# A change to a kernel

A Trainium2 kernel in Tile. Each change is traced through the code before it is run; then its result is given, and at the end why.

## The inputs

From the reference program:

~~~python
kernel_name = 'mk_prb_d1_jaxref_r4_db5d02'
~~~

The reference program's inputs, by name, type and shape:

~~~text
L0_attn_x: float32 [2, 2048, 256]
L0_attn_time_decay: float32 [256]
L0_attn_time_mix_k: float32 [1, 1, 256]
L0_attn_time_mix_v: float32 [1, 1, 256]
L0_attn_time_mix_r: float32 [1, 1, 256]
L0_attn_Wk: float32 [256, 256]
L0_attn_Wv: float32 [256, 256]
L0_attn_Wr: float32 [256, 256]
L0_attn_Wo: float32 [256, 256]
L0_attn_ln_g: float32 [256]
L0_attn_ln_b: float32 [256]
L0_ffn_W1: float32 [8, 256, 1024]
L0_ffn_b1: float32 [8, 1024]
L0_ffn_W2: float32 [8, 1024, 256]
L0_ffn_b2: float32 [8, 256]
L0_ffn_Wr: float32 [256, 8]
L0_ffn_br: float32 [8]
~~~

## The kernel

This version passes the check below. Lines that stand in the diff are not repeated here, as marked.

~~~python
from contextlib import ExitStack
import concourse.bass as bass
import concourse.tile as tile
from concourse import mybir
from concourse.bass import ts
from concourse.masks import make_identity
from concourse._compat import with_exitstack
F32 = mybir.dt.float32
BF16 = mybir.dt.bfloat16
F16 = mybir.dt.float16
I32 = mybir.dt.int32
AF = mybir.ActivationFunctionType
ALU = mybir.AluOpType
AX = mybir.AxisListType
PSUM = bass.MemoryType.PSUM
DRAM = bass.MemoryType.DRAM
SP = mybir.EngineType.SP
LN_EPS = 1e-5
DEN_EPS = 1e-8
FLT_MAX = 3.4028234663852886e38
@with_exitstack
def rwkv_moe_block(
    ctx: ExitStack,
    tc: tile.TileContext,
    x: bass.AP,
    time_decay: bass.AP,
    time_mix_k: bass.AP,
    time_mix_v: bass.AP,
    time_mix_r: bass.AP,
    wkT: bass.AP,
    wvT: bass.AP,
    wrT: bass.AP,
    woT: bass.AP,
    ln_g: bass.AP,
    ln_b: bass.AP,
    w1: bass.AP,
    b1: bass.AP,
    w2: bass.AP,
    b2: bass.AP,
    w_router: bass.AP,
    b_router: bass.AP,
    out: bass.AP,
):
    nc = tc.nc
    P = 128
    B, T, C = x.shape
    E, _, H = w1.shape
    K = 2
    NC = C // P
    NH = H // P
    TB = 512
    NS = TB // P
    NTOK = B * T
    NB = NTOK // TB
    BPS = T // TB
    NT = NTOK // P
    NU = K * NT + E - 1
    NSING = E + 1
    NPAIR = (NU - NSING) // 2
    assert 2 * NPAIR + NSING == NU
    NW = NPAIR + NSING
# ... lines 62 to 77 stand in the diff
    ps_t = ctx.enter_context(tc.tile_pool(name="ps_t", bufs=2, space=PSUM))
    table = dram.tile([NTOK, ROW], F32, name="table")
# ... lines 80 to 88 stand in the diff
    def load_x(b):
        t = rpool.tile([P, NS, C], F32, tag="x", bufs=NB - 1, name=f"x_{b}")
        if b:
            nc.sync.dma_start(t, x_t[:, ts(b, NS), :])
        else:
            for i in range(NS):
                nc.sync.dma_start(t[:, i, :], x_t[:, i, :])
        xts.append(t)
    load_x(0)
    NV = 6
    n_rows = E * NH + NV * NC
    rows = rpool.tile([n_rows, P], F32, bufs=1, name="rows")
    vectors = (
        time_decay,
        time_mix_k.rearrange("a b c -> (a b c)"),
        time_mix_v.rearrange("a b c -> (a b c)"),
        time_mix_r.rearrange("a b c -> (a b c)"),
        ln_g,
        ln_b,
    )
    nc.sync.dma_start(rows[0 : E * NH, :], b1.rearrange("e (c p) -> (e c) p", p=P))
# ... lines 110 to 123 stand in the diff
    wk_sb, wv_sb, wrr_sb, wo_sb = attn_w
    ident = const.tile([P, P], F32, name="ident")
    make_identity(nc, ident)
    upper = const.tile([P, P], BF16, name="upper")
    nc.gpsimd.memset(upper, 1.0)
    nc.gpsimd.affine_select(
        out=upper, in_=upper, compare_op=ALU.is_gt, fill=0.0, base=0,
        pattern=[[1, P]], channel_multiplier=-1,
    )
    power = rout.tile([P, HT], F32, name="power")
# ... lines 134 to 140 stand in the diff
    nc.vector.memset(ones, 1.0)
    restart = rout.tile([P, E, NT], F32, name="restart")
    nc.vector.memset(restart, 1.0)
    nc.vector.memset(restart[:, :, 0:1], 0.0)
    restart3 = rout.tile([P, 3, E], F32, name="restart3")
    nc.vector.memset(restart3, 1.0)
    nc.vector.memset(restart3[:, :, 0:1], 0.0)
    def count(nm, n, dtype=F32, base=0, step=1, chan=0, pool=rout):
        t = pool.tile([P, n], dtype, name=nm)
        nc.gpsimd.iota(
            t, [[step, n]], base=base, channel_multiplier=chan,
            allow_small_or_imprecise_dtypes=True,
        )
# ... lines 154 to 162 stand in the diff
    lo_iota, hi_iota = ramp("lo_iota", P), ramp("hi_iota", NU)
    e_iota = count("e_iota", E)
    k_iota = count("k_iota", KMAX)
    s_iota = count("s_iota", NSING, base=NSING - 1, step=-1)
    u_iota = count("u_iota", NSING, base=2 * NPAIR)
    token = count("token", NT, F32, base=-NTOK // 2, step=P, chan=1)
    rest_row = rout.tile([P, NU], F32, name="rest_row")
    nc.gpsimd.iota(
        rest_row[:, 0 : NU - 1].rearrange("p (a b) -> p a b", b=2), [[0, NU // 2], [P, 2]],
        base=NTOK, channel_multiplier=1, allow_small_or_imprecise_dtypes=True,
    )
    nc.gpsimd.iota(
        rest_row[:, NU - 1 : NU], [[0, 1]], base=NTOK, channel_multiplier=1,
        allow_small_or_imprecise_dtypes=True,
    )
    less = rout.tile([P, NU], F32, name="less")
    nc.gpsimd.tensor_scalar(less, rest_row, float(-NTOK // 2), 0.0, ALU.add, ALU.add)
# ... lines 180 to 222 stand in the diff
                nc.scalar.activation(x2[:, t, :], xt[:, t, :], AF.Identity, bias=m, scale=r)
        nc.sync.dma_start(table_t[:, ts(b, NS), 0:C], x2)
    x2Ts = [None] * NB
# ... lines 226 to 233 stand in the diff
            nc.gpsimd.tensor_copy(xaT[:, :, 0:1], xaTs[b - 1][:, :, TB : TB + 1])
        for c in range(NC):
            tp = ps_t.tile([P, TB], F32, tag="pt", name=f"tp_{b}_{c}")
            for t in range(NS):
                nc.tensor.transpose(tp[:, ts(t, P)], x2[:, t, ts(c, P)], ident)
            nc.scalar.copy(x2T[:, c, :], tp)
            nc.scalar.activation(
                xaT[:, c, 1 : TB + 1], tp, AF.Identity, bias=vec(5, c), scale=vec(4, c)
# ... lines 242 to 290 stand in the diff
    def be(ap):
# ... lines 292 to 321 stand in the diff
    nc.vector.tensor_copy(cols, colp)
    b1cols = dram.tile([E, P, NH], F32, name="b1cols")
# ... lines 324 to 375 stand in the diff
    )
# ... lines 377 to 394 stand in the diff
    nc.tensor.matmul(pre[:, 1, :], ones, hot_flat, start=True, stop=True)
    diff = rt("diff", (P, NT))
    nc.gpsimd.tensor_tensor(diff, m2, m1, ALU.subtract)
    e2 = rt("e2", (P, NT))
# ... lines 399 to 404 stand in the diff
    nc.vector.tensor_tensor_scan(
        cum_flat, restart.rearrange("p e t -> p (e t)"), pre[:, 1, :], 0.0, ALU.mult, ALU.add
    )
    ni = rt("ni", (P, 3, E), I32)
    nc.vector.tensor_copy(ni[:, 0, :], cum[:, :, NT - 1])
    rank = rt("rank", (P, E, NT))
    rank_flat = rank.rearrange("p e t -> p (e t)")
    nc.vector.tensor_tensor(rank_flat, cum_flat, pre[:, 1, :], ALU.subtract)
    nc.vector.tensor_scalar(ni[:, 1, :], ni[:, 0, :], 8, None, ALU.logical_shift_right)
    nc.vector.tensor_scalar(ni[:, 2, :], ni[:, 0, :], 2 * P - 1, None, ALU.bitwise_and)
    nc.vector.tensor_tensor(rank_flat, rank_flat, pre[:, 0, :], ALU.add)
    fhs = rt("fhs", (P, 3, E))
    rem = rt("rem", (P, E))
    nc.vector.tensor_copy(fhs[:, 0, :], ni[:, 1, :])
    nc.vector.tensor_copy(rem, ni[:, 2, :])
    g1 = rt("g1", (P, NT))
    nc.vector.reciprocal(g1, tot)
    nc.vector.tensor_scalar(fhs[:, 1, :], rem, float(P + 1), None, ALU.is_ge)
    nc.vector.scalar_tensor_tensor(
        fhs[:, 2, :], rem, 1.0, fhs[:, 1, :], ALU.is_ge, ALU.subtract
    )
    fcum = rt("fcum", (P, 3, E))
    nc.vector.tensor_tensor_scan(
        fcum.rearrange("p a e -> p (a e)"), restart3.rearrange("p a e -> p (a e)"),
        fhs.rearrange("p a e -> p (a e)"), 0.0, ALU.mult, ALU.add,
    )
    fbef = rt("fbef", (P, 3, E))
    nc.vector.tensor_tensor(fbef, fcum, fhs, ALU.subtract)
    full = fcum[:, 0, E - 1 : E]
    base_h = rt("base_h", (P, E))
    nc.vector.tensor_scalar(base_h, fbef[:, 1, :], full, float(2 * P), ALU.add, ALU.mult)
    base_s = rt("base_s", (P, E))
    nc.vector.tensor_scalar(
        base_s, fbef[:, 2, :], float(-P), float(P * (NU - 1)), ALU.mult, ALU.add
    )
    base_f = rt("base_f", (P, E))
    nc.vector.tensor_scalar(base_f, fbef[:, 0, :], float(2 * P), None, ALU.mult)
    thr = rt("thr", (P, E))
    nc.vector.tensor_scalar(thr, fhs[:, 0, :], float(2 * P), None, ALU.mult)
    nc.vector.tensor_tensor(base_h, base_h, base_s, ALU.subtract)
    nc.vector.tensor_tensor(base_h, base_h, fhs[:, 1, :], ALU.mult)
    nc.vector.tensor_tensor(base_h, base_h, base_s, ALU.add)
    delta = rt("delta", (P, E))
    nc.vector.scalar_tensor_tensor(
        delta, fcum[:, 0, :], float(-2 * P), base_h, ALU.mult, ALU.add
    )
    pos = rt("pos", (P, E, NT))
    nc.vector.tensor_tensor(pos, rank, be(thr), ALU.is_ge)
# ... lines 453 to 459 stand in the diff
    nc.gpsimd.tensor_tensor(r1, hot1, bt(g1), ALU.mult)
    nc.gpsimd.tensor_tensor(r2, hot2, bt(g2), ALU.mult)
    rw = rt("rw", (P, NT, 2 * E))
    nc.gpsimd.tensor_tensor(rw[:, :, 0:E], r2, r1, ALU.add)
    nc.gpsimd.tensor_copy(rw[:, :, E : 2 * E], bt(sd2))
    nc.sync.dma_start(table_t[:, :, C:ROW], rw)
    posk = rt("posk", (P, K, NT))
    for k, h in enumerate((hot1, hot2)):
        at = rt(f"at{k}", tag=("score", "rest")[k])
        nc.vector.tensor_tensor(at, pos.rearrange("p e t -> p t e"), h, ALU.mult)
        nc.vector.tensor_reduce(posk[:, k, :], at, AX.X, ALU.add)
    posi = rt("posi", (P, K * NT), I32)
    nc.vector.tensor_copy(posi, posk.rearrange("p k t -> p (k t)"))
    half = rt("half", (P, 2, K * NT), I32)
    nc.vector.tensor_scalar(half[:, 0, :], posi, P - 1, None, ALU.bitwise_and)
    nc.vector.tensor_scalar(half[:, 1, :], posi, 7, None, ALU.logical_shift_right)
    lohi = rt("lohi", (P, 2, K * NT), F16)
    nc.vector.tensor_copy(lohi, half)
    lo, hi = lohi[:, 0, :], lohi[:, 1, :]
    whose_i = const.tile([P, NW], I32, name="whose_i")
    mine = const.tile([P, NW, E], F32, name="mine")
    def holds(nm, places, limits):
        n, k = places.shape[1], limits.shape[1]
        c = rt(f"{nm}_c", (P, n, k))
        nc.vector.tensor_tensor(
            c, places.unsqueeze(2).to_broadcast([P, n, k]),
            limits.unsqueeze(1).to_broadcast([P, n, k]), ALU.is_ge,
        )
        r = rt(f"{nm}_r", (P, n))
        nc.vector.tensor_reduce(r, c, AX.X, ALU.add)
        return r
    def experts_of_places():
        limits = rt("limits", (P, 2, E))
        nc.vector.tensor_copy(limits[:, 0, :], fcum[:, 0, :])
        nc.vector.tensor_scalar(limits[:, 1, :], fcum[:, 1, :], full, None, ALU.add)
        by_pair = holds("by_pair", k_iota, limits.rearrange("p a e -> p (a e)"))
        by_single = holds("by_single", s_iota, fcum[:, 2, :])
        after = rt("after", (P, KMAX))
        nc.vector.tensor_scalar(after, k_iota, full, float(-E), ALU.is_ge, ALU.mult)
        nc.vector.tensor_tensor(by_pair, by_pair, after, ALU.add)
        whose = rt("whose", (P, NW))
        nc.vector.tensor_copy(whose[:, 0:NPAIR], by_pair[:, 0:NPAIR])
        split = rt("split", (P, NSING))
        used = rt("used", (P, 1))
        nc.vector.tensor_scalar(used, limits[:, 1, E - 1 : E], 2.0, None, ALU.mult)
        nc.vector.tensor_scalar(split, u_iota, used, None, ALU.is_lt)
        n = KMAX - NPAIR
        part = rt("part", (P, 2 * n))
        nc.vector.tensor_copy(
            part.rearrange("p (a b) -> p a b", b=2),
            by_pair[:, NPAIR:KMAX].unsqueeze(2).to_broadcast([P, n, 2]),
        )
        part = part[:, 0:NSING]
        nc.vector.tensor_tensor(part, part, by_single, ALU.subtract)
        nc.vector.tensor_tensor(part, part, split, ALU.mult)
        nc.vector.tensor_tensor(whose[:, NPAIR:NW], part, by_single, ALU.add)
        nc.vector.tensor_scalar_min(whose, whose, float(E - 1))
        nc.vector.tensor_copy(whose_i, whose)
        nc.vector.tensor_tensor(
            mine, whose.unsqueeze(2).to_broadcast([P, NW, E]),
# ... lines 520 to 555 stand in the diff
    nc.vector.tensor_tensor(empty, invs[:, 0, :], less, ALU.mult)
    row = rt("row", (P, NU))
    nc.vector.tensor_tensor(row, invs[:, 1, :], empty, ALU.subtract)
    into = const.tile([P, NU], I32, name="into")
# ... lines 560 to 582 stand in the diff
        if o == 0:
            zs[b] = a1.tile([P, NC, TB], F32, tag="z", name=f"z_{b}")
        d, n = before[o]
        er = kvr[b][:, 2, o, :]
        dn = a1.tile([P, TB], F32, tag="dn", name=f"dn_{b}_{o}")
        nc.vector.tensor_scalar(dn, d, DEN_EPS, None, ALU.add)
        nc.vector.scalar_tensor_tensor(dn, er, 1.0, dn, ALU.add, ALU.mult)
        nc.vector.reciprocal(dn, dn)
        nc.vector.tensor_tensor(zs[b][:, o, :], n, dn, ALU.mult)
    def attended(b):
        z = zs[b]
        o_sb = a1.tile([P, NS, C], F32, tag="o_sb", name=f"o_sb_{b}")
        for t in range(NS):
            op = ps_a.tile([P, C], F32, tag="pa", name=f"op_{b}_{t}")
            for c in range(NC):
                nc.tensor.matmul(
                    op, z[:, c, ts(t, P)], wo_sb[:, c, :], start=(c == 0), stop=(c == NC - 1)
                )
            nc.scalar.copy(o_sb[:, t, :], op)
        return o_sb
    seq = []
    for i in range(NSING):
        seq += [NPAIR - 1 - i, NPAIR + i]
    SW = len(seq)
    seq += list(range(NPAIR - NSING - 1, -1, -1))
    assert len(seq) == NW and seq[SW] < NFULL
# ... lines 609 to 631 stand in the diff
        rows_of[s] = []
        for i, u in enumerate(units(seq[s])):
            g = gpool.tile([P, ROW], F32, tag=f"xg{i}", name=f"xg_{s}_{i}")
            nc.gpsimd.indirect_dma_start(
                out=g, out_offset=None, in_=table,
                in_offset=bass.IndirectOffsetOnAxis(ap=frm[:, u : u + 1], axis=0),
                bounds_check=NTOK - 1,
            )
            rows_of[s].append(g)
    def unnorm(s):
        if s >= NW:
            return
        gates[s] = []
        for i, g in enumerate(rows_of[s]):
            nc.vector.tensor_scalar(
                g[:, 0:C], g[:, 0:C], g[:, C + E : C + E + 1], None, ALU.mult
            )
        for i, g in enumerate(rows_of[s]):
            gm = small.tile([P, E], F32, tag=f"gm{i}", name=f"gm_{s}_{i}")
            nc.vector.tensor_tensor(gm, g[:, C : C + E], mine[:, seq[s], :], ALU.mult)
            gate = small.tile([P, 1], F32, tag=f"gate{i}", bufs=3, name=f"gate_{s}_{i}")
            nc.vector.tensor_reduce(gate, gm, AX.X, ALU.add)
            gates[s].append(gate)
    def turn(s):
        if s >= NW:
            return
        n = len(rows_of[s]) * P
        xp = ps_t.tile([P, NC, n], F32, tag="pt", name=f"xp_{s}")
        for i, g in enumerate(rows_of[s]):
            for c in range(NC):
                nc.tensor.transpose(xp[:, c, ts(i, P)], g[:, ts(c, P)], ident)
# ... lines 663 to 669 stand in the diff
        for j in range(NH):
            hp = ps_h.tile([P, n], F32, tag="ph", name=f"hp_{s}_{j}")
            for c in range(NC):
                nc.tensor.matmul(
                    hp, w1_sb[:, c, ts(j, P)], xT[:, c, :], start=(c == 0), stop=(c == NC - 1)
                )
            h = hpool.tile([P, 2 * P], F32, tag="h", name=f"h_{s}_{j}")
            nc.scalar.activation(h[:, 0:n], hp, AF.Relu, bias=b1_sb[:, j : j + 1])
# ... lines 678 to 684 stand in the diff
            nc.tensor.matmul(
                yp, hs[j][:, ts(i, P)], w2_sb[:, j, :], start=(j == 0), stop=(j == NH - 1)
            )
        y = gpool.tile([P, C], F32, tag="y", bufs=5, name=f"y_{s}_{i}")
        nc.vector.tensor_tensor(y, yp, b2_sb, ALU.add)
        nc.vector.tensor_scalar(y, y, gates[s][i], None, ALU.mult)
        to, last = (acc, NTOK + 2 * P - 1) if s < SW else (out_rows, NTOK - 1)
        return nc.gpsimd.indirect_dma_start(
            out=to, out_offset=bass.IndirectOffsetOnAxis(ap=into[:, u : u + 1], axis=0),
            in_=y, in_offset=None, bounds_check=last, compute_op=ALU.add,
# ... lines 695 to 709 stand in the diff
        if o == 0 and 1 <= b <= NB:
            o_sb = attended(b - 1)
            nc.gpsimd.dma_start(acc_t[:, ts(b - 1, NS), :], o_sb, accum_op=ALU.add)
        if b < NB:
            scans(b, o)
# ... lines 715 to 725 stand in the diff
                adds[1].ins, adds[0].ins.name,
# ... lines 727 to 738 stand in the diff
_INS = [
    _P + "x", _P + "time_decay", _P + "time_mix_k", _P + "time_mix_v", _P + "time_mix_r",
    _P + "Wk", _P + "Wv", _P + "Wr", _P + "Wo", _P + "ln_g", _P + "ln_b",
    _F + "W1", _F + "b1", _F + "W2", _F + "b2", _F + "Wr", _F + "br",
]
_TRANSPOSED = {_P + "Wk", _P + "Wv", _P + "Wr", _P + "Wo"}
def kernel(**inputs):
    import numpy as _np
    import concourse.bacc as _bacc
    import concourse.tile as _tile
    from concourse import mybir as _mybir
    from concourse.bass_utils import run_bass_kernel_spmd as _run
    nc = _bacc.Bacc("TRN2", target_bir_lowering=False, num_devices=1)
    arrays, args = {}, []
    for name in _INS:
        a = _np.asarray(inputs[name])
        a = _np.ascontiguousarray(a.T if name in _TRANSPOSED else a)
        arrays[f"in_{name}_dram"] = a
        args.append(
            nc.dram_tensor(
                f"in_{name}_dram", a.shape, _mybir.dt.from_np(a.dtype), kind="ExternalInput"
            ).ap()
        )
    shape = _np.asarray(inputs[_P + "x"]).shape
    o = nc.dram_tensor("out_0_dram", shape, _mybir.dt.float32, kind="ExternalOutput").ap()
    with _tile.TileContext(nc) as tc:
        rwkv_moe_block(tc, *args, o)
    r = _run(nc, [arrays], core_ids=[0])
    return r.results[0]["out_0_dram"]
~~~

## The check

Each version is built for the chip and then run in the instruction-level simulator with its race detector on. The run must end, and the outputs must be finite and agree with the reference within bounds. A version can fail by a data race, a semaphore race, a deadlock, NaN or inf, wrong values, a read of memory that it has not written, or a refusal by the build. The simulator fills memory that was never written with NaN and refuses most reads of bytes that still belong to an earlier tile. Tile gives a tile its slot at its first write; tiles of one tag take their slots in the order in which the code first writes them, while other ready work may be reordered; a deadlock over slots is found when the kernel is built.

## Change 1, to the kernel above

~~~diff
--- before.py
+++ after.py
@@ -62,16 +62,15 @@
     KMAX = (NU + 1) // 2
     NFULL = -((E * (2 * P - 1) - K * NTOK) // (2 * P))
     ROW = C + 2 * E
-    HEAD = 3
     HT = NT // 2
+    EW = 32
     x_rows = x.rearrange("b t d -> (b t) d")
     x_t = x.rearrange("b (n p) d -> p (b n) d", p=P)
     out_rows = out.rearrange("b t d -> (b t) d")
     const = ctx.enter_context(tc.tile_pool(name="const", bufs=1))
     dram = ctx.enter_context(tc.tile_pool(name="dram", bufs=1, space=DRAM))
     small = ctx.enter_context(tc.tile_pool(name="small", bufs=2))
-    kvr_pool = ctx.enter_context(tc.tile_pool(name="kvr", bufs=HEAD))
-    mixes = ctx.enter_context(tc.tile_pool(name="mixes", bufs=3))
+    kvr_pool = ctx.enter_context(tc.tile_pool(name="kvr", bufs=NB // 2))
     ps_h = ctx.enter_context(tc.tile_pool(name="ps_h", bufs=2, space=PSUM))
     ps_y = ctx.enter_context(tc.tile_pool(name="ps_y", bufs=2, space=PSUM))
     ps_a = ctx.enter_context(tc.tile_pool(name="ps_a", bufs=2, space=PSUM))
@@ -80,9 +79,11 @@
     acc = dram.tile([NTOK + 2 * P, C], F32, name="acc")
     table_t = table.rearrange("(n p) r -> p n r", p=P)
     acc_t = acc[0:NTOK, :].rearrange("(n p) d -> p n d", p=P)
+    projecting = ctx.enter_context(ExitStack())
+    mixes = projecting.enter_context(tc.tile_pool(name="mixes", bufs=6))
     routing = ctx.enter_context(ExitStack())
+    xa_pool = routing.enter_context(tc.tile_pool(name="xa", bufs=1))
     rout = routing.enter_context(tc.tile_pool(name="rout", bufs=1))
-    hmix = routing.enter_context(tc.tile_pool(name="hmix", bufs=6))
     fronts = routing.enter_context(ExitStack())
     rpool = fronts.enter_context(tc.tile_pool(name="rpool", bufs=2, side="right"))
     xts = []
@@ -110,14 +111,15 @@
     for i, v in enumerate(vectors):
         r0 = E * NH + i * NC
         nc.sync.dma_start(rows[r0 : r0 + NC, :], v.rearrange("(c p) -> c p", p=P))
-    wr_sb = const.tile([P, NC, E], F32, name="wr_sb")
-    nc.sync.dma_start(wr_sb, w_router.rearrange("(c p) e -> p c e", p=P))
+    wr_sb = const.tile([P, NC, EW], F32, name="wr_sb")
+    nc.gpsimd.memset(wr_sb, 0.0)
+    nc.sync.dma_start(wr_sb[:, :, 0:E], w_router.rearrange("(c p) e -> p c e", p=P))
     br_bc = const.tile([P, E], F32, name="br_bc")
     nc.sync.dma_start(br_bc, b_router.rearrange("(a e) -> a e", a=1).to_broadcast([P, E]))
-    for b in range(1, NB):
-        load_x(b)
     attn_w = []
-    for nm, src in (("wk", wkT), ("wv", wvT), ("wr", wrT), ("wo", woT)):
+    for b, (nm, src) in zip((4, 5, 6, NB), (("wk", wkT), ("wv", wvT), ("wr", wrT), ("wo", woT))):
+        while len(xts) < b:
+            load_x(len(xts))
         t = const.tile([P, NC, C], F32, name=nm)
         nc.sync.dma_start(t, src.rearrange("(c p) o -> p c o", p=P))
         attn_w.append(t)
@@ -134,7 +136,7 @@
     nc.vector.memset(power, -0.5)
     rr_all = rout.tile([P, NT], F32, name="rr_all")
     ve_all = rout.tile([P, NT], F32, name="ve_all")
-    prio = rout.tile([P, HT, E], F32, name="prio")
+    prio = rout.tile([P, NT, E], F32, name="prio")
     for e in range(E):
         nc.vector.memset(prio[:, :, e : e + 1], float(E - e))
     ones = const.tile([P, P], BF16, name="ones")
@@ -154,9 +156,9 @@
         return t
     CH = 8
     def ramp(nm, n):
-        t = rout.tile([P, n, CH], F16, name=nm)
+        t = rout.tile([P, n, 2], F16, name=nm)
         nc.gpsimd.iota(
-            t, [[1, n], [0, CH]], base=0, channel_multiplier=0,
+            t, [[1, n], [0, 2]], base=0, channel_multiplier=0,
             allow_small_or_imprecise_dtypes=True,
         )
         return t
@@ -180,43 +182,39 @@
     zero = rpool.tile([P, C], F32, bufs=1, name="zero")
     nc.gpsimd.memset(zero, 0.0)
     sd2 = const.tile([P, NT], F32, name="sd2")
-    sps = [ps_y.tile([P, HT, E], F32, tag="py", name=f"sp{h}") for h in range(2)]
-    kvr = [None] * NB
+    sps = [ps_y.tile([P, HT, EW], F32, tag="py", name=f"sp{h}") for h in range(2)]
     rrs, mrrs, xaTs = [None] * NB, [None] * NB, [None] * NB
-    def stats(blocks):
-        n = len(blocks) * NS
-        b0 = blocks[0]
+    def stats(b):
         def mk(nm, shape):
-            return rpool.tile(shape, F32, bufs=1, name=f"{nm}_{b0}")
-        st = mk("st", [P, n, 6])
-        mv = mk("mv", [P, n, 2])
-        for i in range(n):
-            nc.vector.bn_stats(st[:, i, :], xts[b0 + i // NS][:, i % NS, :])
+            return rpool.tile(shape, F32, bufs=1, name=f"{nm}_{b}")
+        st = mk("st", [P, NS, 6])
+        mv = mk("mv", [P, NS, 2])
+        for i in range(NS):
+            nc.vector.bn_stats(st[:, i, :], xts[b][:, i, :])
             nc.vector.bn_aggr(mv[:, i, :], st[:, i, :])
         mean, var = mv[:, :, 0], mv[:, :, 1]
-        at = slice(b0 * NS, b0 * NS + n)
-        w = mk("w", [P, n])
+        at = ts(b, NS)
+        w = mk("w", [P, NS])
         nc.gpsimd.tensor_scalar(w, var, 1.0 + LN_EPS, LN_EPS * LN_EPS, ALU.mult, ALU.add)
-        rr = rr_all[:, at]
-        nc.gpsimd.tensor_tensor(rr, w, power[:, 0:n], ALU.pow)
+        rrs[b] = rr_all[:, at]
+        nc.gpsimd.tensor_tensor(rrs[b], w, power[:, 0:NS], ALU.pow)
         nc.gpsimd.tensor_scalar(ve_all[:, at], var, LN_EPS, 0.0, ALU.add, ALU.add)
-        mrr = mk("mrr", [P, n])
-        nc.vector.scalar_tensor_tensor(mrr, mean, -1.0, rr, ALU.mult, ALU.mult)
-        for i, b in enumerate(blocks):
-            rrs[b], mrrs[b] = rr[:, ts(i, NS)], mrr[:, ts(i, NS)]
+        mrrs[b] = (mean, mk("mrr", [P, NS]))
     def divisors(half):
         at = slice(half * HT, (half + 1) * HT)
-        rs = rt(f"rs{half}", (P, HT))
-        nc.gpsimd.tensor_tensor(rs, ve_all[:, at], power, ALU.pow)
-        inv_rr = rt(f"inv_rr{half}", (P, HT))
-        nc.vector.reciprocal(inv_rr, rr_all[:, at])
-        nc.vector.tensor_tensor(sd2[:, at], rs, inv_rr, ALU.mult)
+        nc.gpsimd.tensor_tensor(rs[:, at], ve_all[:, at], power, ALU.pow)
+    def undivided():
+        inv_rr = rt("inv_rr", (P, NT))
+        nc.vector.reciprocal(inv_rr, rr_all)
+        nc.vector.tensor_tensor(sd2, rs, inv_rr, ALU.mult)
     x2s = [None] * NB
     def normed(b):
         xt = xts[b]
+        mean, mrr = mrrs[b]
+        nc.vector.scalar_tensor_tensor(mrr, mean, -1.0, rrs[b], ALU.mult, ALU.mult)
         x2 = x2s[b] = rpool.tile([P, NS, C], F32, tag="x2", bufs=3, name=f"x2_{b}")
         for t in range(NS):
-            r, m = rrs[b][:, t : t + 1], mrrs[b][:, t : t + 1]
+            r, m = rrs[b][:, t : t + 1], mrr[:, t : t + 1]
             if t:
                 nc.vector.tensor_scalar(x2[:, t, :], xt[:, t, :], r, m, ALU.mult, ALU.add)
             else:
@@ -226,8 +224,7 @@
     def turned(b):
         x2 = x2s[b]
         x2T = x2Ts[b] = rpool.tile([P, NC, TB], F32, tag="x2T", name=f"x2T_{b}")
-        home = rpool if b < HEAD else const
-        xaT = xaTs[b] = home.tile([P, NC, TB + 1], F32, bufs=1, name=f"xaT_{b}")
+        xaT = xaTs[b] = xa_pool.tile([P, NC, TB + 1], F32, name=f"xaT_{b}")
         if b % BPS == 0:
             nc.gpsimd.memset(xaT[:, :, 0:1], 0.0)
         else:
@@ -242,49 +239,66 @@
             )
     s8s = [None] * NB
     def scored(b):
-        p8 = ps_a.tile([E, TB], F32, tag="pa", name=f"p8_{b}")
+        p8 = ps_a.tile([P, P], F32, tag="pa", name=f"p8_{b}")
         for c in range(NC):
-            nc.tensor.matmul(
-                p8, wr_sb[:, c, :], x2Ts[b][:, c, :], start=(c == 0), stop=(c == NC - 1)
-            )
-        s8s[b] = rpool.tile([E, TB], F32, tag="s8", name=f"s8_{b}")
+            for t in range(NS):
+                nc.tensor.matmul(
+                    p8[t * EW : (t + 1) * EW, :], wr_sb[:, c, :], x2Ts[b][:, c, ts(t, P)],
+                    start=(c == 0), stop=(c == NC - 1), skip_group_check=True,
+                    tile_position=(0, t * EW),
+                )
+        s8s[b] = rpool.tile([P, P], F32, tag="s8", name=f"s8_{b}")
         nc.scalar.copy(s8s[b], p8)
     def routed(b):
-        for t in range(NS):
-            i = b * NS + t
-            nc.tensor.transpose(sps[i // HT][:, i % HT, :], s8s[b][:, ts(t, P)], ident[:E, :E])
-    head_mixes = []
-    def blend(b):
-        now, last = xaTs[b][:, :, 1 : TB + 1], xaTs[b][:, :, 0:TB]
-        dx = mixes.tile([P, NC, TB], F32, tag="dx", bufs=1, name=f"dx_{b}")
-        nc.vector.tensor_tensor(dx, now, last, ALU.subtract)
-        ms = []
-        for i in range(3):
-            pool = hmix if b < HEAD and len(head_mixes) % 9 < 6 else mixes
-            head_mixes.append(0)
-            m = pool.tile([P, NC, TB], F32, tag="mix", name=f"mix{i}_{b}")
-            for c in range(NC):
-                nc.vector.scalar_tensor_tensor(
-                    m[:, c, :], dx[:, c, :], vec(1 + i, c), last[:, c, :], ALU.mult, ALU.add
-                )
-            ms.append(m)
-            yield ms
-        return
-    def project(b, ms, i, o):
-        if kvr[b] is None:
-            kvr[b] = kvr_pool.tile([P, 3, NC, TB], F32, tag="kvr", name=f"kvr_{b}")
-        w, f, sign = ((wk_sb, AF.Exp, 1.0), (wv_sb, AF.Copy, 1.0), (wrr_sb, AF.Exp, -1.0))[i]
-        p = ps_a.tile([P, TB], F32, tag="pa", name=f"p{i}_{b}_{o}")
-        for c in range(NC):
-            nc.tensor.matmul(
-                p, w[:, c, ts(o, P)], ms[i][:, c, :], start=(c == 0), stop=(c == NC - 1)
-            )
-        nc.scalar.activation(kvr[b][:, i, o, :], p, f, scale=sign)
+        i = b * NS % HT
+        sp = sps[b * NS // HT][:, i : i + NS, :]
+        nc.tensor.transpose(sp.rearrange("p t e -> p (t e)"), s8s[b], ident)
+    blends = [[] for _ in range(NB)]
+    def blender():
+        for b in range(NB):
+            now, last = xaTs[b][:, :, 1 : TB + 1], xaTs[b][:, :, 0:TB]
+            dx = mixes.tile([P, NC, TB], F32, tag="dx", bufs=1, name=f"dx_{b}")
+            nc.vector.tensor_tensor(dx, now, last, ALU.subtract)
+            for i in range(3):
+                m = mixes.tile([P, NC, TB], F32, tag="mix", name=f"mix{i}_{b}")
+                for c in range(NC):
+                    nc.vector.scalar_tensor_tensor(
+                        m[:, c, :], dx[:, c, :], vec(1 + i, c), last[:, c, :],
+                        ALU.mult, ALU.add,
+                    )
+                blends[b].append(m)
+                yield
+    blending = blender()
+    def mix(n):
+        for _ in range(n):
+            next(blending)
+    kvr = [None] * NB
+    def pieces():
+        for b in range(NB):
+            pool = kvr_pool if b < NB // 2 else kvr_late
+            kvr[b] = pool.tile([P, 3, NC, TB], F32, tag="kvr", name=f"kvr_{b}")
+            for i, (w, f, sign) in enumerate(
+                ((wk_sb, AF.Exp, 1.0), (wv_sb, AF.Copy, 1.0), (wrr_sb, AF.Exp, -1.0))
+            ):
+                for o in range(NC):
+                    m = blends[b][i]
+                    p = ps_a.tile([P, TB], F32, tag="pa", name=f"p{i}_{b}_{o}")
+                    for c in range(NC):
+                        nc.tensor.matmul(
+                            p, w[:, c, ts(o, P)], m[:, c, :], start=(c == 0), stop=(c == NC - 1)
+                        )
+                    nc.scalar.activation(kvr[b][:, i, o, :], p, f, scale=sign)
+                    yield
+    projected = pieces()
+    def some(n):
+        for _ in range(n):
+            next(projected)
     def rt(nm, shape=(P, NT, E), dtype=F32, tag=None):
         return rout.tile(list(shape), dtype, tag=tag or nm, name=nm)
-    score, rest, cand = rt("score"), rt("rest"), rt("cand", (P, HT, E))
+    rs = rt("rs", (P, NT))
+    score, rest, cand = rt("score"), rt("rest"), rt("cand")
     hot1, hot2 = rt("hot1"), rt("hot2")
-    m1, m2, top = rt("m1", (P, NT)), rt("m2", (P, NT)), rt("top", (P, HT))
+    m1, m2, top = rt("m1", (P, NT)), rt("m2", (P, NT)), rt("top", (P, NT))
     hot = rt("hot", (P, E, NT), BF16)
     def bt(ap, n=NT):
         return ap.unsqueeze(2).to_broadcast([P, n, E])
@@ -292,30 +306,30 @@
         return ap.unsqueeze(2).to_broadcast([P, E, NT])
     def first_best(s, m, h):
         nc.vector.tensor_reduce(m, s, AX.X, ALU.max)
-        nc.vector.tensor_tensor(cand, s, bt(m, HT), ALU.is_equal)
+        nc.vector.tensor_tensor(cand, s, bt(m), ALU.is_equal)
         nc.vector.tensor_tensor(cand, cand, prio, ALU.mult)
         nc.vector.tensor_reduce(top, cand, AX.X, ALU.max)
-        nc.vector.tensor_tensor(h, cand, bt(top, HT), ALU.is_equal)
-    def best_two(half):
-        t = slice(half * HT, (half + 1) * HT)
-        s = score[:, t, :]
-        nc.vector.tensor_tensor(s, sps[half], bt(sd2[:, t], HT), ALU.mult)
+        nc.vector.tensor_tensor(h, cand, bt(top), ALU.is_equal)
+    def best_two():
+        for half in range(2):
+            t = slice(half * HT, (half + 1) * HT)
+            nc.vector.tensor_tensor(
+                score[:, t, :], sps[half][:, :, 0:E], bt(sd2[:, t], HT), ALU.mult
+            )
         nc.vector.tensor_tensor(
-            s, s, br_bc.unsqueeze(1).to_broadcast([P, HT, E]), ALU.add
-        )
-        nc.vector.tensor_scalar_max(s, s, 0.0)
-        first_best(s, m1[:, t], hot1[:, t, :])
+            score, score, br_bc.unsqueeze(1).to_broadcast([P, NT, E]), ALU.add
+        )
+        nc.vector.tensor_scalar_max(score, score, 0.0)
+        first_best(score, m1, hot1)
         flat = "p t e -> p (t e)"
         nc.vector.scalar_tensor_tensor(
-            rest[:, t, :].rearrange(flat), hot1[:, t, :].rearrange(flat), -FLT_MAX,
-            s.rearrange(flat), ALU.mult, ALU.add,
-        )
-        first_best(rest[:, t, :], m2[:, t], hot2[:, t, :])
-        nc.vector.tensor_tensor(
-            hot[:, :, t].rearrange("p e t -> p t e"), hot1[:, t, :], hot2[:, t, :], ALU.add
-        )
+            rest.rearrange(flat), hot1.rearrange(flat), -FLT_MAX, score.rearrange(flat),
+            ALU.mult, ALU.add,
+        )
+        first_best(rest, m2, hot2)
+        nc.vector.tensor_tensor(hot.rearrange("p e t -> p t e"), hot1, hot2, ALU.add)
     order = ctx.enter_context(tc.manual_schedule())
-    stats([0])
+    stats(0)
     colp = ps_t.tile([P, n_rows], F32, tag="pt", name="colp")
     nc.tensor.transpose(colp, rows, ident[:n_rows, :n_rows])
     cols = const.tile([P, n_rows], F32, name="cols")
@@ -324,52 +338,62 @@
     def vec(i, c):
         j = E * NH + i * NC + c
         return cols[:, j : j + 1]
+    td = const.tile([P, NC], F32, name="td")
+    stats(1)
     normed(0)
-    stats([1])
     turned(0)
+    stats(2)
     normed(1)
-    stats([2, 3])
     scored(0)
     turned(1)
-    td = const.tile([P, NC], F32, name="td")
     nc.scalar.activation(td, cols[:, E * NH : E * NH + NC], AF.Exp)
-    normed(2)
+    stats(3)
+    mix(3)
     routed(0)
     scored(1)
+    normed(2)
+    some(1)
     turned(2)
+    routed(1)
+    stats(4)
     normed(3)
-    stats([4, 5])
-    routed(1)
+    some(2)
     scored(2)
     turned(3)
+    divisors(0)
+    stats(5)
     normed(4)
-    blends = [None] * NB
-    for blends[0] in blend(0):
-        pass
-    normed(5)
-    stats([6, 7])
     routed(2)
+    some(2)
     scored(3)
     turned(4)
-    normed(6)
-    divisors(0)
+    mix(3)
     routed(3)
+    some(1)
+    stats(6)
+    normed(5)
     scored(4)
     turned(5)
-    normed(7)
-    best_two(0)
+    stats(7)
+    normed(6)
     routed(4)
+    some(2)
     scored(5)
     turned(6)
+    divisors(1)
+    normed(7)
     routed(5)
+    some(2)
     scored(6)
     turned(7)
-    divisors(1)
-    for blends[1] in blend(1):
-        pass
+    mix(3)
     routed(6)
+    some(2)
     scored(7)
+    some(1)
     routed(7)
+    undivided()
+    best_two()
     nc.sync.dma_start(
         b1cols.rearrange("e p h -> p e h"),
         cols[:, 0 : E * NH].rearrange("p (e h) -> p e h", e=E),
@@ -377,18 +401,9 @@
     nc.sync.dma_start(acc[0:NTOK, :], x_rows)
     for i in range(2):
         nc.sync.dma_start(acc[NTOK + i * P : NTOK + (i + 1) * P, :], zero)
-    def filler():
-        for b in range(HEAD):
-            for i in range(3):
-                for o in range(NC):
-                    project(b, blends[b], i, o)
-                    yield
-    fill = filler()
-    def some(n):
-        for _ in range(n):
-            next(fill, None)
+    fronts.close()
+    kvr_late = ctx.enter_context(tc.tile_pool(name="kvr_late", bufs=NB // 2, side="right"))
     some(3)
-    best_two(1)
     pre = ps_t.tile([P, 2, E * NT], F32, tag="pt", name="pre")
     hot_flat = hot.rearrange("p e t -> p (e t)")
     nc.tensor.matmul(pre[:, 0, :], upper, hot_flat, start=True, stop=True)
@@ -399,6 +414,7 @@
     nc.scalar.activation(e2, diff, AF.Exp)
     tot = rt("tot", (P, NT))
     nc.gpsimd.tensor_scalar(tot, e2, 1.0, 0.0, ALU.add, ALU.add)
+    mix(3)
     some(2)
     cum = rt("cum", (P, E, NT))
     cum_flat = cum.rearrange("p e t -> p (e t)")
@@ -453,7 +469,8 @@
     nc.vector.tensor_tensor(pos, pos, be(delta), ALU.mult)
     nc.vector.tensor_tensor(pos, pos, rank, ALU.add)
     nc.vector.tensor_tensor(pos, pos, be(base_f), ALU.add)
-    some(4)
+    mix(3)
+    some(8)
     g2 = rt("g2", (P, NT))
     nc.gpsimd.tensor_tensor(g2, e2, g1, ALU.mult)
     r1, r2 = rt("r1", tag="cum"), rt("r2", tag="rank")
@@ -520,36 +537,40 @@
             e_iota.unsqueeze(1).to_broadcast([P, NW, E]), ALU.is_equal,
         )
     inv = ps_y.tile([P, 2 * NU], F32, tag="py", name="inv")
-    opool = routing.enter_context(tc.tile_pool(name="opool", bufs=2))
+    opool = routing.enter_context(tc.tile_pool(name="opool", bufs=3))
     for i0 in range(0, K * NT, CH):
-        a = opool.tile([P, P, CH], F16, tag="oh_a", name=f"oh_a_{i0}")
-        cols_of = lo[:, i0 : i0 + CH].unsqueeze(1)
-        nc.vector.tensor_tensor(a, lo_iota, cols_of.to_broadcast([P, P, CH]), ALU.is_equal)
-        bq = opool.tile([P, 2, NU, CH], F16, tag="oh_b", name=f"oh_b_{i0}")
-        cols_of = hi[:, i0 : i0 + CH].unsqueeze(1)
-        nc.vector.tensor_tensor(
-            bq[:, 0], hi_iota, cols_of.to_broadcast([P, NU, CH]), ALU.is_equal
-        )
+        tables = []
+        for nm, n, src, ramp2 in (("a", P, lo, lo_iota), ("b", NU, hi, hi_iota)):
+            t = opool.tile([P, CH // 2, n, 2], F16, tag=f"oh_{nm}", name=f"oh_{nm}_{i0}")
+            nc.vector.tensor_tensor(
+                t,
+                ramp2.unsqueeze(1).to_broadcast([P, CH // 2, n, 2]),
+                src[:, i0 : i0 + CH].rearrange("p (a b) -> p a b", b=2).unsqueeze(2)
+                .to_broadcast([P, CH // 2, n, 2]),
+                ALU.is_equal,
+            )
+            tables.append(t)
+        a, bq = tables
+        bt_ = opool.tile([P, CH // 2, NU, 2], F16, tag="oh_t", name=f"oh_t_{i0}")
         for i in range(CH):
             t = (i0 + i) % NT
-            nc.scalar.activation(
-                bq[:, 1, :, i], bq[:, 0, :, i], AF.Copy, scale=token[:, t : t + 1]
-            )
-        if i0 == CH:
-            for blends[2] in blend(2):
-                pass
-        if i0 == 4 * CH:
+            at = (slice(None), i // 2, slice(None), i % 2)
+            nc.scalar.activation(bt_[at], bq[at], AF.Copy, scale=token[:, t : t + 1])
+        if i0 // CH == 3:
+            mix(3)
+        elif i0 // CH == 5:
             experts_of_places()
-        if i0 // CH in (3, 6):
-            some(1)
+            mix(3)
+        elif i0 // CH == 7:
+            mix(1)
         for i in range(CH):
-            nc.tensor.matmul(
-                inv.rearrange("p (a u) -> p a u", a=2), a[:, :, i], bq[:, :, :, i],
-                start=(i0 + i == 0), stop=(i0 + i == K * NT - 1),
-            )
-    fronts.close()
-    gpool = ctx.enter_context(tc.tile_pool(name="gpool", bufs=3, side="right"))
-    wpool = ctx.enter_context(tc.tile_pool(name="wpool", bufs=3, side="right"))
+            for j, right in enumerate((bq, bt_)):
+                nc.tensor.matmul(
+                    inv[:, j * NU : (j + 1) * NU], a[:, i // 2, :, i % 2],
+                    right[:, i // 2, :, i % 2],
+                    start=(i0 + i == 0 and j == 0), stop=(i0 + i == K * NT - 1 and j == 1),
+                )
+        some((1, 1, 1, 3, 1, 4, 1, 0)[i0 // CH])
     invs = rt("invs", (P, 2, NU))
     nc.vector.tensor_copy(invs, inv.rearrange("p (a u) -> p a u", a=2))
     empty = rt("empty", (P, NU))
@@ -560,23 +581,26 @@
     nc.vector.tensor_tensor(into, row, rest_row, ALU.add)
     frm = const.tile([P, NU], I32, name="frm")
     nc.vector.tensor_scalar_min(frm, into, float(NTOK - 1))
-    some(7)
+    mix(2)
     routing.close()
-    a1 = ctx.enter_context(tc.tile_pool(name="a1", bufs=1))
-    a2 = ctx.enter_context(tc.tile_pool(name="a2", bufs=2))
-    hpool = ctx.enter_context(tc.tile_pool(name="hpool", bufs=2 * NH))
+    gpool = ctx.enter_context(tc.tile_pool(name="gpool", bufs=3, side="right"))
+    wpool = ctx.enter_context(tc.tile_pool(name="wpool", bufs=2, side="right"))
     before = {}
     def scans(b, o):
         first = b % BPS == 0
         ek, v = kvr[b][:, 0, o, :], kvr[b][:, 1, o, :]
         decay = td[:, o : o + 1].to_broadcast([P, TB])
-        d = a2.tile([P, TB], F32, tag=f"den{o}", name=f"den_{b}_{o}")
-        n = a2.tile([P, TB], F32, tag=f"num{o}", name=f"num_{b}_{o}")
-        last = [0.0 if first else t[:, TB - 1 : TB] for t in before.get(o, (None, None))]
-        nc.vector.tensor_tensor_scan(d, decay, ek, 0.0 if first else last[0], ALU.mult, ALU.add)
+        last = [0.0, 0.0]
+        if not first:
+            for i, t in enumerate(before[o]):
+                last[i] = small.tile([P, 1], F32, tag=f"last{o}{i}", name=f"last{i}_{b}_{o}")
+                nc.scalar.copy(last[i], t[:, TB - 1 : TB])
+        d = a1.tile([P, TB], F32, tag=f"den{o}", name=f"den_{b}_{o}")
+        n = a1.tile([P, TB], F32, tag=f"num{o}", name=f"num_{b}_{o}")
+        nc.vector.tensor_tensor_scan(d, decay, ek, last[0], ALU.mult, ALU.add)
         kv = a1.tile([P, TB], F32, tag="kv", name=f"kv_{b}_{o}")
         nc.vector.tensor_tensor(kv, ek, v, ALU.mult)
-        nc.vector.tensor_tensor_scan(n, decay, kv, 0.0 if first else last[1], ALU.mult, ALU.add)
+        nc.vector.tensor_tensor_scan(n, decay, kv, last[1], ALU.mult, ALU.add)
         before[o] = (d, n)
     zs = {}
     def gated(b, o):
@@ -609,23 +633,30 @@
     def units(w):
         return [2 * w, 2 * w + 1] if w < NPAIR else [NPAIR + w]
     weights, rows_of, xTs, gates = {}, {}, {}, {}
-    def load_weights(s):
+    def expert_of(s):
+        w = seq[s]
+        return nc.values_load(
+            whose_i[0:1, w : w + 1], engines=[SP], min_val=0, max_val=E - 1,
+            skip_runtime_bounds_check_because="held to the experts by a minimum above",
+        )
+    def load_first(s):
         if s >= NW:
             return
-        w = seq[s]
-        ev = nc.values_load(
-            whose_i[0:1, w : w + 1], engines=[SP], min_val=0, max_val=E - 1,
-            skip_runtime_bounds_check_because="held to the experts by a minimum above",
-        )
-        b1_sb = wpool.tile([P, NH], F32, tag="b1", name=f"b1_{s}")
+        ev = expert_of(s)
+        b1_sb = wpool.tile([P, NH], F32, tag="b1", bufs=3, name=f"b1_{s}")
         nc.sync.dma_start(b1_sb, b1cols[bass.ds(ev, 1)].rearrange("a p h -> p (a h)"))
-        w1_sb = wpool.tile([P, NC, H], F32, tag="w1", name=f"w1_{s}")
+        w1_sb = wpool.tile([P, NC, H], F32, tag="w1", bufs=3, name=f"w1_{s}")
         nc.sync.dma_start(w1_sb, w1[bass.ds(ev, 1)].rearrange("a (c p) h -> p (a c) h", p=P))
+        weights[s, 1] = (w1_sb, b1_sb)
+    def load_second(s):
+        if s >= NW:
+            return
+        ev = expert_of(s)
         b2_sb = wpool.tile([P, C], F32, tag="b2", name=f"b2_{s}")
         nc.sync.dma_start(b2_sb, b2[bass.ds(ev, 1), :].to_broadcast([P, C]))
         w2_sb = wpool.tile([P, NH, C], F32, tag="w2", name=f"w2_{s}")
         nc.sync.dma_start(w2_sb, w2[bass.ds(ev, 1)].rearrange("a (c p) d -> p (a c) d", p=P))
-        weights[s] = (w1_sb, b1_sb, w2_sb, b2_sb)
+        weights[s, 2] = (w2_sb, b2_sb)
     def gather(s):
         if s >= NW:
             return
@@ -663,7 +694,7 @@
         xT = xTs[s] = gpool.tile([P, NC, n], F32, tag="xT", bufs=2, name=f"xT_{s}")
         nc.vector.tensor_copy(xT, xp)
     def first_product(s):
-        w1_sb, b1_sb = weights[s][0:2]
+        w1_sb, b1_sb = weights[s, 1]
         xT = xTs[s]
         n = xT.shape[2]
         hs = []
@@ -678,7 +709,7 @@
             hs.append(h)
         return hs
     def second_product(s, hs, i):
-        w2_sb, b2_sb = weights[s][2:4]
+        w2_sb, b2_sb = weights[s, 2]
         u = units(seq[s])[i]
         yp = ps_y.tile([P, C], F32, tag="py", name=f"yp_{s}_{i}")
         for j in range(NH):
@@ -695,15 +726,21 @@
         )
     gather(0)
     gather(1)
-    load_weights(0)
-    load_weights(1)
+    load_first(0)
+    load_second(0)
+    load_first(1)
+    some(8)
     unnorm(0)
     turn(0)
+    some(2)
     unnorm(1)
-    ahead, last_o = None, None
+    projecting.close()
+    a1 = ctx.enter_context(tc.tile_pool(name="a1", bufs=1))
+    hpool = ctx.enter_context(tc.tile_pool(name="hpool", bufs=2 * NH))
     for s in range(NW):
         if s != SW:
-            load_weights(s + 2)
+            load_second(s + 1)
+            load_first(s + 2)
         gather(s + 2)
         hs = first_product(s)
         b, o = divmod(s, NC)
@@ -715,11 +752,6 @@
         turn(s + 1)
         if b < NB:
             gated(b, o)
-        if o == 1 and ahead is not None:
-            for i in range(3):
-                for oo in range(NC):
-                    project(ahead, blends[ahead], i, oo)
-            ahead = None
         adds = [second_product(s, hs, i) for i in range(len(units(seq[s])))]
         if len(adds) == 2:
             tc.declare_no_dep(
@@ -727,12 +759,9 @@
                 reason="a pair's two units hold different tokens",
             )
         unnorm(s + 2)
-        if o == 0 and HEAD <= b + 2 < NB:
-            ahead = b + 2
-            for blends[ahead] in blend(ahead):
-                pass
         if s == SW - 1:
-            load_weights(s + 3)
+            load_second(s + 2)
+            load_first(s + 3)
             nc.sync.dma_start(out_rows, acc[0:NTOK, :])
 _P = "L0_attn_"
 _F = "L0_ffn_"
~~~

### Trace

1. The diff, hunk by hunk.
 - Header: HEAD goes, EW = 32 arrives; `kvr` has NB//2 bufs; `mixes` (6 bufs) moves into a new `projecting` stack; `xa` pool is new and `hmix` goes.
 - Loads: `wr_sb` is padded to EW columns with a memset; x loads interleave with wk, wv, wr, wo.
 - `prio`, `cand`, `top` become NT wide; ramps become `[P, n, 2]`.
 - `stats` handles one block; `mrr` is written in `normed`; `divisors` splits off `undivided`.
 - `scored` uses four column tiles, `routed` one transpose per block.
 - `blender` and `pieces` generators replace `blend` and `project`; the front sequence is reordered.
 - `fronts.close()` moves earlier and `kvr_late` opens on the right side.
 - One-hot tables get a new layout plus an `oh_t` tag; `inv` is written by two matmuls per column.
 - `a2` merges into `a1` with a single buffer; `last` tiles are added.
 - Weight loads split into first (3 bufs) and second (2 bufs).

2. Sizes. `stats(7)` and `turned(7)` give NB = 8, so NTOK = 4096, NS = 4, NT = 32, HT = 16. The eight-entry tuple fits K*NT/CH = 8. The unrolled counts fit NC = 2, C = 256. E = 8 and H = 1024 are assumed below: NU = 71, NSING = 9, NPAIR = 31, NW = 40, SW = 18. E*NH + 12 = 76 rows fits 128.

3. Do the generators run dry or run ahead? The front `some` calls give 1+2+2+1+2+2+2+1 = 13. Then 3, 2 and 8 give 26, the loop tuple adds 12 for 38, then 8 and 2 give 48 = NB*3*NC. `next` is never called a 49th time. `mix`: three threes in the front, two in routing, then 3, 3, 1, 2 = 24 = 3*NB. Also exact.

4. Can a piece name a mix not yet made? Piece n reads mix n//2. At 5 pieces 3 mixes exist; at 13, 9; at 18, 12; at 26, 15; at 32, 18 (piece 31 reads mix 15); at 38, 21 or more; then 24. Always ahead.

5. Can a mix wait for a slot whose readers come later? Mix k reuses mix k-6, so it needs 2(k-5) pieces issued. k = 6..8 needs at most 6, with 10 issued. k = 9..11 needs 12, has 16. k = 12..14 needs 18, has exactly 18. k = 15..17 needs 24, has 29. k = 18..20 needs 30, has 33. k = 21 needs 32, has 38. k = 22, 23 needs 36, has 38. No cycle. `dx` has one buffer, but its third reader precedes the next block's write.

6. Front slots. x2T_2 in `turned(2)` needs `scored(0)`, already issued; x2T_3 needs `scored(1)`, before it. s8_2 needs `routed(0)`; s8_5 needs `routed(3)`; both earlier. x2_3 needs `turned(0)`. x has 7 bufs, so x_7 waits for `normed(0)`. `normed(0)` reads only x_0 and its statistics, and nothing issued ahead of it needs x_7, so that wait ends.

7. Statistics. `divisors(0)` reads `ve_all[:, 0:16]`, written by `stats(0..3)`; `divisors(1)` follows `stats(7)`. `undivided()` reads all of `rs` and `rr_all` and precedes `best_two()`, which reads `sd2`. `mrr` is written in `normed` before its slices are read. All written first.

8. `scored`: four matmuls write `p8[t*32:(t+1)*32, :]`, each [32,128], with starts interleaved: c=0 for t = 0..3, then c=1. Does t=3's start clear t=0's bits? The Trainium skill's PSUM page states that the clear covers the bank times the written 32-partition quadrants, so each t owns its quadrant. It also lets different column tiles share a bank on disjoint partitions. Position (0, 32t) matches the output start partition. The columns from E to 31 of `wr_sb` are zeroed by the memset before the DMA into 0:E, so all of `s8` is finite.

9. `routed`: `s8` [128 (t,e), 128 tokens] transposes to `[tokens, t*32+e]`, and `sps[...][:, i:i+4, :]` holds exactly those 128 contiguous columns. For b=4, i = 0 in the second tile. Each `sp` is 16*32*4 = 2048 bytes, one bank. Only 0:E is read. `inv` takes the third `py` slot after `best_two` has read sp0.

10. `best_two` on full NT: `first_best` takes the equality, multiplies by `prio` and keeps the top, the same tie rule over more rows.

11. `fronts.close()`: does anything read `rpool` afterwards? The last use is `zero` in the two acc DMAs, before it. xaT tiles live in `xa` and are read until `mix(2)`, which precedes `routing.close()`. `kvr_late` is first used at piece 24, within the `some(8)` that follows its creation. Left pools close as opool, rout, xa, then mixes; `a1` and `hpool` open afterwards. Stack order holds, and all 48 pieces precede `projecting.close()`.

12. One-hot layout. `t[:, a, n, b]` compares n with `lo[i0+2a+b]`; column i is read at `[i//2, :, i%2]`. Three free dimensions per operand; output and operand shapes agree. Tokens -2048..2047 are exact in F16. `bt_` is fully written by eight activations.

13. `inv`: only the first j=0 matmul starts. Is j=1's first, without start, adding to stale data? The PSUM page states that start clears bits over the whole 2 KiB bank on the written quadrants (M = 128, all four), so j=1 finds clear bits and overwrites its disjoint columns. The single stop falls on the last j=1.

14. Space, in bytes. const and small about 12,600; kvr 49,152; mixes 28,672; xa about 33,000; kvr_late 49,152; opool about 13,000; rout about 23,000 when its tiles are listed. Routing total about 208,600 against about 208 KiB. Front, with rpool about 53,200 in place of opool and kvr_late: about 199,700. Late: 12,600 + 98,304 + gpool 15,744 + wpool 43,104 + a1 20,480 + hpool 16,384 = 206,600. All fit under the assumed E and H, the routing phase by only some 4 KiB.

15. `a1` single buffers. den for (b+1,o) reuses (b,o): its readers are `gated(b,o)`, one block earlier, and the `last` copy, issued just before the new write. `z` is read by `attended(b-1)` before `gated(b,0)` writes again. No self-wait, and the carried value survives in `last`.

16. Weights. In step s, w2_{s+1} needs w2_{s-1} finished and w1_{s+2} needs w1_{s-1}; both were used in step s-1. At s = 17 the extra calls load second(19) and first(20) after second_product(17), and s = 18 skips. Each key `(s,1)` and `(s,2)` exists before use.

17. Lines left out could still name a removed symbol; no printed line does. The riskiest access is the interleaved start in `p8`, closed by the quadrant-wise clear, followed by the tight routing space. No fault was found, so the forecast is that the version passes.

Verdict before the run: it passes the check (chance of passing: 80 in 100).

### Result

The version passed the check.

## Why change 1 passed

A near version read memory that it had not written, or went out of bounds:

~~~text
RuntimeError: Attempt to read data for sbuf tensor kvr_7_1294 (id: 234) accessed memory that's potentially conflicting with
  - x_1_110 (line 91, id: 10)
~~~

From that version to this one:

~~~diff
--- before.py
+++ after.py
@@ -471,5 +471,5 @@
     nc.vector.tensor_tensor(pos, pos, be(base_f), ALU.add)
     mix(3)
-    some(9)
+    some(8)
     g2 = rt("g2", (P, NT))
     nc.gpsimd.tensor_tensor(g2, e2, g1, ALU.mult)
@@ -538,5 +538,5 @@
         )
     inv = ps_y.tile([P, 2 * NU], F32, tag="py", name="inv")
-    opool = routing.enter_context(tc.tile_pool(name="opool", bufs=2))
+    opool = routing.enter_context(tc.tile_pool(name="opool", bufs=3))
     for i0 in range(0, K * NT, CH):
         tables = []
@@ -562,7 +562,4 @@
             experts_of_places()
             mix(3)
-            some(6)
-        elif i0 // CH == 6:
-            some(3)
         elif i0 // CH == 7:
             mix(1)
@@ -574,4 +571,5 @@
                     start=(i0 + i == 0 and j == 0), stop=(i0 + i == K * NT - 1 and j == 1),
                 )
+        some((1, 1, 1, 3, 1, 4, 1, 0)[i0 // CH])
     invs = rt("invs", (P, 2, NU))
     nc.vector.tensor_copy(invs, inv.rearrange("p (a u) -> p a u", a=2))
@@ -732,5 +730,5 @@
     load_second(0)
     load_first(1)
-    some(7)
+    some(8)
     unnorm(0)
     turn(0)
~~~

The place most easily broken is the hand-split schedule of the generator `projected = pieces()`. It is advanced only by `some(n)`, and nothing in the code drains it, so the calls must add up to NB*3*NC = 48 (NB = 8, NC = 2).

This version has 13 in the front, then 3, 2 and `some(8)` for 26. The tuple `some((1, 1, 1, 3, 1, 4, 1, 0)[i0 // CH])` adds 12, and `some(8)` and `some(2)` bring 48, all before `projecting.close()`.

The near version had 13+3+2+9, then 6+3 in the loop, then 7 and 2: 45. Pieces 45 to 47 were never issued. They write `kvr[7][:, 1, 1, :]`, `kvr[7][:, 2, 0, :]` and `kvr[7][:, 2, 1, :]`. `scans(7, 1)` reads the first and `gated(7, o)` the other two.

`kvr_late` opens on the right side after `fronts.close()`, where `rpool` held x_1, so unwritten bytes of kvr_7 still belonged to x_1. The message names exactly kvr_7 and x_1; which of those reads tripped it is likely `gated(7, 0)`, the earliest. The rule, that in most reads every byte must have been written under the new tile, comes from the check and the message. The change of `opool` from 2 to 3 buffers has no part in this.

On a chip. No chip run of this version is shown, and a pass in the simulator leaves that open.

The trace in hindsight. The forecast was right. Step 3 decided it: its sum, "13. Then 3, 2 and 8 give 26 … then 8 and 2 give 48", recounts correctly and is the count the near version missed by three. It did not spell out that a short count leaves kvr_7 unwritten.

Step 9 is false: "`inv` takes the third `py` slot". `ps_y` has bufs=2; `inv` is the third tile and reuses the slot of sp0, as the step's own wait on sp0 implies.

Steps 2 and 14 rest on assumed E and H, and step 14 gives its `rout` total without the list; the pass settles that the build found space. Step 17 ranked `p8` above the piece count. Its "Lines left out could still name a removed symbol" is also wrong: every mark in the kernel names lines that stand in the diff, so no line was hidden.

To carry over. When work is issued through a generator advanced by scattered `some(n)` calls, add up every call against the number of yields before the pool closes: a count short by fewer pieces than one tile takes leaves the last tile partly unwritten with no build error.
